# Filler matmuls that keep TensorE busy across the end of the output phase and the start of the expert phase

A Trainium2 kernel in raw Bass, reviewed for correctness before it was run.

## The reference

~~~python
import numpy as np
import jax
import jax.numpy as jnp
def _softmax(x, axis=-1):
    return jax.nn.softmax(x, axis=axis)
def _gelu(x):
    return jax.nn.gelu(x, approximate=True)
def _silu(x):
    return jax.nn.silu(x)
def _sigmoid(x):
    return jax.nn.sigmoid(x)
def _layernorm(x, axis=-1, eps=1e-05):
    m = jnp.mean(x, axis=axis, keepdims=True)
    v = jnp.var(x, axis=axis, keepdims=True)
    return (x - m) / jnp.sqrt(v + eps)
def _scatter_add(tgt, idx, src, axis=0):
    return tgt.at[idx].add(src)
def _segment_sum(src, seg, n):
    return jax.ops.segment_sum(src, seg, n)
kernel_name = 'mk_conv_attn_hybrid_d2_conv_nchw512_r2_44bffa'
def setup_inputs(seed: int=0):
    np.random.seed(seed)
    _w = jnp.asarray
    def _rec_inputs():
        import jax
        import jax.numpy as jnp
        _gk = jax.random.key(seed)
        x = 7.22e-05 + 1 * jax.random.normal(jax.random.fold_in(_gk, 1), (4, 256, 32, 32), jnp.float32)
        return x
    x = _rec_inputs()
    def _L0_conv_setup():
        import jax, jax.numpy as jnp
        import numpy as np
        C = 256
        C8 = C // 8
        key = jax.random.key(seed)
        kx, kq, kk, kv = jax.random.split(key, 4)
        x = jax.random.normal(kx, (4, C, 32, 32), dtype=jnp.float32)
        wq = jax.random.normal(kq, (C8, C), dtype=jnp.float32) * (1.0 / np.sqrt(C))
        wk = jax.random.normal(kk, (C8, C), dtype=jnp.float32) * (1.0 / np.sqrt(C))
        wv = jax.random.normal(kv, (C, C), dtype=jnp.float32) * (1.0 / np.sqrt(C))
        gamma = jnp.full((1,), 0.1, dtype=jnp.float32)
        return {'x': x, 'wq': wq, 'wk': wk, 'wv': wv, 'gamma': gamma}
    _L0_conv_all = _L0_conv_setup()
    _L0_conv_in = {k: v for k, v in _L0_conv_all.items() if k in ('wq', 'wk', 'wv', 'gamma')}
    del _L0_conv_all
    def _L1_attn_setup():
        import jax, jax.numpy as jnp
        import numpy as np
        NUM_GROUPS = 32
        NUM_HEADS = 8
        EPS = 1e-05
        key = jax.random.key(seed)
        ks = jax.random.split(key, 4)
        B, N, C = (4, 1024, 256)
        s = 0.02
        return {'x': jax.random.normal(ks[0], (B, N, C), jnp.float32), 'gn_scale': jnp.ones((C,), jnp.float32), 'gn_bias': jnp.zeros((C,), jnp.float32), 'w_qkv': jax.random.normal(ks[1], (C, 3 * C), jnp.float32) * s, 'b_qkv': jnp.zeros((3 * C,), jnp.float32), 'w_proj': jax.random.normal(ks[2], (C, C), jnp.float32) * s, 'b_proj': jnp.zeros((C,), jnp.float32)}
    _L1_attn_all = _L1_attn_setup()
    _L1_attn_in = {k: v for k, v in _L1_attn_all.items() if k in ('gn_scale', 'gn_bias', 'w_qkv', 'b_qkv', 'w_proj', 'b_proj')}
    del _L1_attn_all
    def _L1_ffn_setup():
        import jax, jax.numpy as jnp
        import numpy as np
        E, D, H = (8, 256, 1024)
        B, N = (8, 256)
        key = jax.random.key(seed)
        ks = jax.random.split(key, 4)
        def init(k, shape, fan_in):
            return jax.random.normal(k, shape, jnp.float32) * (1.0 / np.sqrt(fan_in))
        return {'x': jax.random.normal(ks[0], (B, N, D), jnp.float32), 'Wr': init(ks[1], (D, E), D), 'br': jnp.zeros((E,), jnp.float32), 'W1': init(ks[2], (E, D, H), D), 'b1': jnp.zeros((E, H), jnp.float32), 'W2': init(ks[3], (E, H, D), H), 'b2': jnp.zeros((E, D), jnp.float32)}
    _L1_ffn_all = _L1_ffn_setup()
    _L1_ffn_in = {k: v for k, v in _L1_ffn_all.items() if k in ('Wr', 'br', 'W1', 'b1', 'W2', 'b2')}
    del _L1_ffn_all
    return {'x': x, 'L0_conv_wq': _L0_conv_in['wq'], 'L0_conv_wk': _L0_conv_in['wk'], 'L0_conv_wv': _L0_conv_in['wv'], 'L0_conv_gamma': _L0_conv_in['gamma'], 'L1_attn_gn_scale': _L1_attn_in['gn_scale'], 'L1_attn_gn_bias': _L1_attn_in['gn_bias'], 'L1_attn_w_qkv': _L1_attn_in['w_qkv'], 'L1_attn_b_qkv': _L1_attn_in['b_qkv'], 'L1_attn_w_proj': _L1_attn_in['w_proj'], 'L1_attn_b_proj': _L1_attn_in['b_proj'], 'L1_ffn_Wr': _L1_ffn_in['Wr'], 'L1_ffn_br': _L1_ffn_in['br'], 'L1_ffn_W1': _L1_ffn_in['W1'], 'L1_ffn_b1': _L1_ffn_in['b1'], 'L1_ffn_W2': _L1_ffn_in['W2'], 'L1_ffn_b2': _L1_ffn_in['b2']}
def reference(x, L0_conv_wq, L0_conv_wk, L0_conv_wv, L0_conv_gamma, L1_attn_gn_scale, L1_attn_gn_bias, L1_attn_w_qkv, L1_attn_b_qkv, L1_attn_w_proj, L1_attn_b_proj, L1_ffn_Wr, L1_ffn_br, L1_ffn_W1, L1_ffn_b1, L1_ffn_W2, L1_ffn_b2):
    import jax
    import jax.numpy as jnp
    def _L0_conv_ref(x, wq, wk, wv, gamma):
        import jax, jax.numpy as jnp
        import numpy as np
        C = 256
        C8 = C // 8
        b, c, h, w = x.shape
        hw = h * w
        xf = x.reshape(b, c, hw)
        q = jnp.einsum('oc,bcn->bno', wq, xf)
        k = jnp.einsum('oc,bcn->bon', wk, xf)
        v = jnp.einsum('oc,bcn->bon', wv, xf)
        scores = jnp.einsum('bio,boj->bij', q, k)
        attn = jax.nn.softmax(scores, axis=1)
        feats = jnp.einsum('bci,bij->bcj', v, attn)
        feats = feats.reshape(b, c, h, w)
        return gamma * feats + x
    def _L1_attn_ref(x, gn_scale, gn_bias, w_qkv, b_qkv, w_proj, b_proj):
        import jax, jax.numpy as jnp
        import numpy as np
        NUM_GROUPS = 32
        NUM_HEADS = 8
        EPS = 1e-05
        B, N, C = x.shape
        G = NUM_GROUPS
        H = NUM_HEADS
        d = C // H
        xg = x.reshape(B, N, G, C // G)
        mean = xg.mean(axis=(1, 3), keepdims=True)
        var = xg.var(axis=(1, 3), keepdims=True)
        h = ((xg - mean) * jax.lax.rsqrt(var + EPS)).reshape(B, N, C)
        h = h * gn_scale + gn_bias
        qkv = h @ w_qkv + b_qkv
        qkv = qkv.reshape(B, N, H, 3, d)
        q, k, v = (qkv[..., 0, :], qkv[..., 1, :], qkv[..., 2, :])
        scores = jnp.einsum('bnhd,bmhd->bhnm', q, k) * (1.0 / np.sqrt(d)).astype(x.dtype)
        attn = jax.nn.softmax(scores, axis=-1)
        vals = jnp.einsum('bhnm,bmhd->bnhd', attn, v).reshape(B, N, C)
        out = vals @ w_proj + b_proj
        return out + x
    def _L1_ffn_ref(x, Wr, br, W1, b1, W2, b2):
        import jax, jax.numpy as jnp
        import numpy as np
        E, D, H = (8, 256, 1024)
        B, N = (8, 256)
        b, n, d = x.shape
        xt = x.reshape(-1, d)
        route_prob = jax.nn.softmax(xt.astype(jnp.float32) @ Wr + br, axis=-1)
        routes = jnp.argmax(route_prob, axis=-1)
        p_max = jnp.max(route_prob, axis=-1)
        def expert_step(acc, inp):
            w1, bb1, w2, bb2, e = inp
            h = jax.nn.gelu(xt @ w1 + bb1, approximate=False)
            y = h @ w2 + bb2
            return (acc + y * (routes == e)[:, None].astype(y.dtype), None)
        out, _ = jax.lax.scan(expert_step, jnp.zeros_like(xt), (W1, b1, W2, b2, jnp.arange(E)))
        out = out * (p_max / jax.lax.stop_gradient(p_max))[:, None]
        return out.reshape(b, n, d)
    def _gn(v, G=32, eps=1e-05):
        B_, C_, H_, W_ = v.shape
        g = v.reshape(B_, G, C_ // G, H_, W_)
        m = jnp.mean(g, axis=(2, 3, 4), keepdims=True)
        s = jnp.var(g, axis=(2, 3, 4), keepdims=True)
        return ((g - m) / jnp.sqrt(s + eps)).reshape(v.shape)
    def _ln_c(v, eps=1e-06):
        m = jnp.mean(v, axis=1, keepdims=True)
        s = jnp.var(v, axis=1, keepdims=True)
        return (v - m) / jnp.sqrt(s + eps)
    def _ln_t(v, eps=1e-05):
        m = jnp.mean(v, axis=-1, keepdims=True)
        s = jnp.var(v, axis=-1, keepdims=True)
        return (v - m) / jnp.sqrt(s + eps)
    def _to_tokens(v):
        B_, C_, H_, W_ = v.shape
        return v.reshape(B_, C_, H_ * W_).transpose(0, 2, 1)
    def _from_tokens(t, like):
        B_, C_, H_, W_ = like.shape
        return t.transpose(0, 2, 1).reshape(B_, C_, H_, W_)
    x = _L0_conv_ref(x, L0_conv_wq, L0_conv_wk, L0_conv_wv, L0_conv_gamma)
    t = _to_tokens(x)
    t = t + _L1_attn_ref(_ln_t(t), L1_attn_gn_scale, L1_attn_gn_bias, L1_attn_w_qkv, L1_attn_b_qkv, L1_attn_w_proj, L1_attn_b_proj)
    t = t + _L1_ffn_ref(_ln_t(t), L1_ffn_Wr, L1_ffn_br, L1_ffn_W1, L1_ffn_b1, L1_ffn_W2, L1_ffn_b2)
    x = _from_tokens(t, x)
    return x
_drawn_inputs = setup_inputs
def setup_inputs(seed=0):
    import zlib
    import numpy as np
    out = dict(_drawn_inputs(seed))
    spreads = {'L1_attn_gn_scale': (1.0, 0.6),
     'L1_attn_gn_bias': (0.0, 0.277),
     'L1_attn_b_qkv': (0.0, 0.1),
     'L1_attn_b_proj': (0.0, 0.1),
     'L1_ffn_br': (0.0, 0.1),
     'L1_ffn_b1': (0.0, 0.1),
     'L1_ffn_b2': (0.0, 0.1)}
    factors = {'L1_attn_w_qkv': 2.874}
    for name, (base, spread) in spreads.items():
        noise = np.random.default_rng([zlib.crc32(name.encode()), seed]).standard_normal(out[name].shape)
        drawn = base * np.exp(spread * noise) if base else spread * noise
        out[name] = jnp.asarray(drawn.astype(out[name].dtype))
    for name, factor in factors.items():
        out[name] = (out[name] * factor).astype(out[name].dtype)
    return out
~~~

## The kernel before

This version passed the check below.

Parts that the change does not touch are left out, as marked.

~~~python
from contextlib import ExitStack
import numpy as np
import concourse.bass as bass
from concourse import mybir
F32 = mybir.dt.float32
F32R = mybir.dt.float32r
I32 = mybir.dt.int32
ALU = mybir.AluOpType
ACT = mybir.ActivationFunctionType
AX = mybir.AxisListType
P = 128
B, C, N = 4, 256, 1024
CT = C // P
NB = N // P
HALF = 512
D = 32
NH = C // D
HG = P // D
GROUPS = 32
E, H = 8, 1024
KC = H // P
TB = B * NB
TILES = TB + E - 1
REGION = TB * P + P
QUARTER = N // 4
ADDED = 6
STACK = 3 * D
ROWS = STACK + 2
LN_EPS, GN_EPS = 1e-5, 1e-5
SCALE = float(1.0 / np.sqrt(D))
RSQRT_SEED = float(0x5F3759DF)
# ... lines 32 to 55 left out
class Phase:
    def __init__(self, nc, ctx, tag):
        self.nc, self.ctx, self.tag = nc, ctx, tag
    def sb(self, name, shape, dt=F32):
        return self.ctx.enter_context(self.nc.sbuf_tensor(self.tag + name, shape, dt))
    def ps(self, name, shape):
        return self.ctx.enter_context(self.nc.psum_tensor(self.tag + name, shape, F32))
    def sems(self, *names):
        got = [self.ctx.enter_context(self.nc.semaphore(self.tag + n)) for n in names]
# ... lines 65 to 75 left out
def moments(nc, st, mv, bst, pause):
    st.wait()
    nc.vector.memset(pause[:, :], 0.0)
    for j in range(NB):
        st.did(nc.vector.bn_aggr(mv[:, j, :], bst[:, j, :]))
def turn(nc, dst, blocks, ident):
    for j in range(NB):
        last = nc.tensor.transpose(dst[:, j // 4, j % 4 * P:(j % 4 + 1) * P], blocks(j), ident[:, :])
# ... lines 84 to 91 left out
SLOTS = HG
LEAD = 2 * NB - 2
EARLY = 2
STACK_DMAS = 7
class Heads:
# ... lines 97 to 108 left out
    def sb(self, name, shape, dt=F32):
        return self.memory.enter_context(self.nc.sbuf_tensor("s_" + name, shape, dt, side="right"))
# ... lines 111 to 125 left out
    def maxima(self, pe, ps_m, g, s, nb, first=False):
        n_st, m_st = self.stk[s]
        for half in range(2):
            if not first:
                pe.wait_ge(self.v_max, 2 * g + half - 1)
            self.nc.tensor.matmul(ps_m[:, half, :], n_st[0:STACK, nb * P:(nb + 1) * P],
                                  m_st[0:STACK, half * HALF:(half + 1) * HALF], start=True, stop=True).then_inc(self.pe_max, 1)
    def block_max(self, dve, ps_m, g, k, nb):
        for half in range(2):
            dve.wait_ge(self.pe_max, 2 * g + half + 1)
            self.nc.vector.tensor_reduce(self.nmax[k][:, nb, half:half + 1], ps_m[:, half, :], AX.X, ALU.max,
                                         negate=True).then_inc(self.v_max, 1)
    def least(self, dve, t, j, first=False):
        h, nm = SLOTS * t + j, self.nmax[j % 2]
# ... lines 140 to 142 left out
        self.nc.vector.tensor_reduce(self.nmaxes[:, :], nm[:, :, :], AX.X, ALU.min).then_inc(self.v_mh, 1)
    def max_turn(self, pe, dst, ident, t, j):
        pe.wait_ge(self.v_mh, SLOTS * t + j + 1)
        self.nc.tensor.transpose(dst[0:NB, 0:P], self.nmaxes[:, :], ident[:, :]).then_inc(self.pe_maxt, 1)
    def row_hi(self, act, src, t, j, first=False):
        act.wait_ge(self.pe_maxt, SLOTS * t + j + 1)
# ... lines 149 to 159 left out
def conv_phase(nc, io, keep, hd):
    with ExitStack() as ctx:
# ... lines 162 to 206 left out
        PIECES = 4
        HEAD_BLOCKS = (2, 2, 2, 2, 2, 1, 1, 1, 1)
# ... lines 209 to 219 left out
        with nc.Block() as block:
# ... lines 221 to 307 left out
            def _(act):
# ... lines 309 to 332 left out
                def heads_in(b):
# ... lines 334 to 342 left out
                    for it in range(4):
                        if b == B - 1 and it == 3:
                            hd.row_hi(act, ps_v[:, 0, :], 0, 0, first=True)
                        act.wait_ge(pe_qk1, 4 * b + it + 1)
                        if b or it >= 2:
# ... lines 348 to 366 left out
                heads_in(B - 1)
            @block.tensor
            def _(pe):
                def project(b):
# ... lines 371 to 376 left out
                    for half in range(2):
                        if b == 0 and half == 1:
                            pe.wait_ge(xc_in, 16)
                        for t in range(CT):
                            last = nc.tensor.matmul(ps_m[0:2 * D, half, :], w_qk0[:, t, :],
                                                    x_c[:, t, half * HALF:(half + 1) * HALF], start=(t == 0), stop=(t == CT - 1))
                    last.then_inc(pe_qk0, 1)
                def values_piece(b, n):
# ... lines 385 to 391 left out
                    for j in range(2):
                        for t in range(CT):
                            last = nc.tensor.matmul(ps_v[:, n % 2, j * C:(j + 1) * C],
                                                    x_c[:, t, (2 * n + j) * P:(2 * n + j + 1) * P], w_v0[:, t, :],
                                                    start=(t == 0), stop=(t == CT - 1))
                    last.then_inc(pe_v0, 1)
                def maxima(b, nb):
# ... lines 399 to 401 left out
                    for half in range(2):
                        if b + nb:
                            pe.wait_ge(v_max, 2 * (b * NB + nb) + half - 1)
                        nc.tensor.matmul(ps_m[:, half, :], n_st[0:STACK, nb * P:(nb + 1) * P],
                                         m_st[0:STACK, half * HALF:(half + 1) * HALF], start=True, stop=True).then_inc(pe_max, 1)
                def max_turn(b):
                    pe.wait_ge(v_split, b + 1)
                    if b == 0:
                        pe.wait_ge(a_v0, PIECES)
                    else:
                        pe.wait_ge(v_res0, NB * b - 1)
                    nc.tensor.transpose(turned_max, raw(msplit[:, :]), ident[:, :]).then_inc(pe_maxt, 1)
                def scores(b, m):
                    n_st, m_st = stk[b % 2]
# ... lines 416 to 423 left out
                    for half in range(2):
                        last = nc.tensor.matmul(ps_e[m % 2][:, half, :], m_st[:, m * P:(m + 1) * P],
                                                n_st[:, half * HALF:(half + 1) * HALF], start=True, stop=True)
                    last.then_inc(pe_exp, 1)
                def outputs(b, j):
# ... lines 429 to 435 left out
                    for m in range(NB):
                        last = nc.tensor.matmul(ps_v[:, j % 2, 0:C + 1], expd[:, m, j * P:(j + 1) * P],
                                                val[b % 2][:, m, :], start=(m == 0), stop=(m == NB - 1))
                    last.then_inc(pe_pv0, 1)
                def norms(b, part):
                    if part == 0:
                        pe.wait_ge(v_ln, b + 1)
                        for t in range(CT):
                            turn(nc, ps_e[t], lambda j: lnt[:, j, t * P:(t + 1) * P], ident).then_inc(pe_lnt, 1)
                    else:
                        if b + 2 < B:
# ... lines 447 to 449 left out
                        pe.wait_ge(*((v_gst, 2 * b + 2), (v_gdev, b + 1))[part - 1])
                        nc.tensor.matmul(sums, gmat[:, :], (mvc[:, :, 0], gw[:, :])[part - 1], start=True, stop=True).then_inc(pe_gn, 1)
                        pe.wait_ge(v_sums, 2 * b + part)
                def heads_qk(b, it):
# ... lines 454 to 459 left out
                    for i, (w, h) in enumerate(products):
                        if i == 2 and it == 0:
                            pe.wait_ge(v_hlo, 2 * b + 2)
                        for half in range(2):
                            for t in range(CT):
                                last = nc.tensor.matmul(ps_e[it % 2][:, half, :], w_qk1s[w][:, t, it, :],
                                                        h[:, t, half * HALF:(half + 1) * HALF],
                                                        start=(i == 0 and t == 0), stop=(i == 2 and t == CT - 1))
                    last.then_inc(pe_qk1, 1)
                def heads_v(b, q):
                    pe.wait_ge(v_lo, 4 * b + 3 + q)
                    for j in range(4):
                        toks = slice((4 * q + j) * P, (4 * q + j + 1) * P)
                        products = [(h[:, t, toks], w_v1s[w][:, t, :]) for h, w in ((h_hi, 0), (h_hi, 1), (h_lo, 0)) for t in range(CT)]
                        for i, (h, w) in enumerate(products):
                            last = nc.tensor.matmul(ps_e[q][:, j // 2, j % 2 * C:(j % 2 + 1) * C], h, w,
                                                    start=(i == 0), stop=(i == len(products) - 1))
                    last.then_inc(pe_v1, 1)
# ... lines 478 to 514 left out
                for i, (part, n) in enumerate(last_image):
# ... lines 516 to 523 left out
                    if (part, n) == (heads_qk, 2):
                        pe.wait_ge(v_res0, NB * B)
                        hd.max_turn(pe, ps_v[:, 0, :], ident, 0, 0)
            @block.vector
            def _(dve):
# ... lines 529 to 538 left out
                def block_max(b, nb):
                    for half in range(2):
                        dve.wait_ge(pe_max, 2 * (b * NB + nb) + half + 1)
                        nc.vector.tensor_reduce(nmax[b % 2][:, nb, half:half + 1], ps_m[:, half, :], AX.X, ALU.max,
                                                negate=True).then_inc(v_max, 1)
                def split_max(b):
                    dve.wait_ge(v_max, 2 * (b * NB + NB))
# ... lines 546 to 656 left out
                for i, (part, n) in enumerate(last_image):
                    part(B - 1, n)
                    first = sum(HEAD_BLOCKS[:i])
                    for g in range(first, first + HEAD_BLOCKS[i]):
# ... lines 661 to 663 left out
                        if g == NB - 1:
                            hd.least(dve, 0, 0, first=True)
                    if (part, n) == (heads_qk, 2):
                        hd.row_lo(dve, ps_v[:, 0, :], 0, 0)
def head_phase(nc, io, keep, sems, hd):
    with ExitStack() as ctx:
        ph = Phase(nc, ctx, "h_")
        sb, ps, sem = ph.sb, ph.ps, ph.sems
        HEADS = B * NH
        ident, ones = keep["ident"], sb("ones", [P, D])
        hd.slots(range(EARLY, SLOTS))
        stk, vh = hd.stk, hd.vh
# ... lines 676 to 680 left out
        rc8 = [sb(f"rc8{k}", [P, 4, 2]) for k in range(2)]
        ps_m, ps_e = keep["ps_v0"], [keep["ps_v1"], ps("ps_e1", [P, 2, HALF])]
        ps_o = [ps(f"ps_o{k}", [P, HALF]) for k in range(2)]
        stack_in, maxrow_in = hd.stack_in, hd.maxrow_in
        ones_in = sem("ones_in")
# ... lines 686 to 695 left out
        def stream(eng, head):
            head(0, 0, first=True)
            with eng.Fori(0, HEADS // SLOTS - 1) as t:
                for j in range(1, SLOTS + 1):
# ... lines 700 to 702 left out
        with nc.Block() as block:
# ... lines 704 to 754 left out
            def _(act):
# ... lines 756 to 779 left out
                outputs(HEADS // SLOTS - 1, SLOTS - 1)
            @block.tensor
            def _(pe):
                nc.tensor.transpose(ps_o[1][:, 0:P], ident[:, :], ident[:, :]).then_inc(pe_ot, 1)
                nc.tensor.transpose(ps_o[1][:, 0:P], ident[:, :], ident[:, :]).then_inc(pe_sum, 1)
                def scores(s, m):
                    n_st, m_st = stk[s]
                    for half in range(2):
                        last = nc.tensor.matmul(ps_e[m % 2][:, half, :], m_st[:, m * P:(m + 1) * P],
                                                n_st[:, half * HALF:(half + 1) * HALF], start=True, stop=True)
                    last.then_inc(pe_exp, 1)
                def outputs(t, j):
                    pe.wait_ge(a_o, SLOTS * t + j + 1)
                    for q in range(4):
                        last = nc.tensor.transpose(ps_o[j % 2][:, q * P:(q + 1) * P], osum[:, q * P:(q + 1) * P], ident[:, :])
                    last.then_inc(pe_ot, 1)
                def values(j, m):
                    for q in range(4):
                        mm = nc.tensor.matmul(ps_o[j % 2][q * D:(q + 1) * D, 0:QUARTER], vh[j % SLOTS][:, m, :],
                                              expd[:, m, q * QUARTER:(q + 1) * QUARTER], start=(m == 0), stop=(m == NB - 1))
                    if m < ADDED:
                        mm.then_inc(pe_pv, 1)
                def sums(j, e, done, last=False):
                    for q in range(4):
                        mm = nc.tensor.matmul(ps_o[j % 2][q * D:(q + 1) * D, QUARTER:2 * QUARTER], ones[:, :],
                                              e[:, q * QUARTER:(q + 1) * QUARTER], start=False, stop=last, skip_group_check=True)
                    mm.then_inc(done, 1)
                def tail(j):
# ... lines 808 to 816 left out
                def turn_vals(i):
                    pe.wait_ge(*((sems["a_vt"], i) if i else (hd.v_max, 2 * NB * HEADS)))
                    turn(nc, ps_m, lambda j: vals_t[:, i, j, :], ident).then_inc(sems["pe_vt"], 1)
                def project(q):
                    if q == 0:
# ... lines 822 to 824 left out
                def all_sums(t, j):
                    pe.wait_ge(g_add, (ADDED - 1) * (SLOTS * t + j + 1))
                    sums(j, added[j % 2], pe_sum, last=True)
                def head(t, j, first=False, left=SLOTS):
                    h = SLOTS * t + j
# ... lines 830 to 843 left out
                    for c in range(NB // 2):
# ... lines 845 to 852 left out
                        if c == 0:
# ... lines 854 to 856 left out
                            if left >= 1:
                                hd.max_turn(pe, ps_o[j % 2], ident, t, j + 1)
                        else:
                            if c == 1:
# ... lines 861 to 907 left out
TABLE_CONSTS = (("expert_no", [P, E]), ("region", [P, E]), ("steps128", [P, TB]), ("tile_no", [P, TILES]))
READY_IMAGES = 2
READY = READY_IMAGES * NB - (E - 1)
SCANNED = 1
class Schedule:
    def __init__(self, nc, ctx):
        def sb(name, shape, dt=F32):
            return ctx.enter_context(nc.sbuf_tensor("tab_" + name, shape, dt))
        self.nc = nc
        self.v_step, self.v_experts, self.v_start = (ctx.enter_context(nc.semaphore(n)) for n in
# ... lines 918 to 962 left out
        step(vec.tensor_scalar(end[:, :], ntile[:, :], -1.0, 0.0, ALU.add, ALU.max))
        step(vec.tensor_tensor(tiled2, tiled, over_t(end[:, :]), ALU.min))
        step(vec.scalar_tensor_tensor(tiled, tiled2, float(P), over_t(rows[:, :]), ALU.mult, ALU.add))
        step(vec.tensor_tensor(tiled2, over_e(texp), over_t(keep["expert_no"][:, :]), ALU.is_equal))
        step(vec.tensor_tensor(tiled, tiled, tiled2, ALU.mult))
        step(vec.tensor_reduce(start, tiled, AX.X, ALU.add))
        vec.tensor_copy(self.start_i[:, first:first + n], start).then_inc(self.v_start, 1)
    def early(self, dve, keep, have):
        self.tiles_of(dve, self.full, have, keep, full=True)
        self.scan(dve, self.full)
        self.place(dve, self.full, keep["region"], keep, 0, READY)
        step, vec = self.stepped(dve), self.nc.vector
        step(vec.tensor_scalar(self.used[:, :], self.base[SCANNED][:, :], -1.0, float(READY), ALU.mult, ALU.add))
        step(vec.tensor_scalar(self.used[:, :], self.used[:, :], 0.0, None, ALU.max))
        step(vec.tensor_tensor(self.used[:, :], self.used[:, :], self.full[:, :], ALU.min))
    def late(self, dve, keep, have, part):
        if part:
            self.place(dve, self.ntile, self.rows, keep, READY, TILES - READY)
            return
        self.tiles_of(dve, self.ntile, have, keep, full=False)
        step, vec = self.stepped(dve), self.nc.vector
        step(vec.tensor_tensor(self.ntile[:, :], self.ntile[:, :], self.used[:, :], ALU.subtract))
        step(vec.scalar_tensor_tensor(self.rows[:, :], self.used[:, :], float(P), keep["region"][:, :], ALU.mult, ALU.add))
        self.scan(dve, self.ntile)
OUTPUT_CONSTS = 8
def rows_out(pool, io, keep, sems, b, which=range(NB)):
    done = sems["last_scattered" if b == B - 1 else "ready_scattered" if b < READY_IMAGES else "scattered"]
    for i in (b * NB + j for j in which):
        pool.indirect_dma_start(io["xs_scr"][:, :], bass.IndirectOffsetOnAxis(ap=keep["pos"][:, i:i + 1], axis=0),
                                keep["lnt"][:, i, :], None).then_inc(done, 16)
def first_weights(keep):
    both = keep["lnt"][:, :, :].rearrange("p t c -> p (t c)")
    return [both[:, k * CT * H:(k + 1) * CT * H].rearrange("p (t h) -> p t h", h=H) for k in range(2)]
def output_phase(nc, io, keep, sems):
    with ExitStack() as ctx:
        ph = Phase(nc, ctx, "c_")
        sb, ps, sem = ph.sb, ph.ps, ph.sems
        ident, b_rt, w_pr, w_rt, vals_t, lnt = (keep[n] for n in ("ident", "b_rt", "w_pr", "w_rt", "vals_t", "lnt"))
        token_id, before, allones, expert_rev = (keep[n] for n in ("token_id", "before", "allones", "expert_rev"))
        logits = sb("logits", [P, NB, E])
        onehot, work, work2 = sb("onehot", [P, NB, E]), sb("work", [P, NB, E]), sb("work2", [P, NB, E])
        top, pos_f = sb("top", [P, NB]), sb("pos_f", [P, NB])
        pos, prior = keep["pos"], keep["prior"]
        vals_c, l2_c, lg = keep["vals_c"], sb("l2_c", [P, CT, N]), sb("lg", [P, QUARTER])
        keep["res2"], keep["res3"] = sb("res2", [P, NB, C]), sb("res3", [P, NB, C])
        res = [keep[f"res{b}"] for b in range(B)]
        bst, mv = sb("bst", [P, NB, 6]), sb("mv", [P, NB, 2])
        pause = sb("pause", [P, 1])
        var, tmp = sb("var", [P, NB]), sb("tmp", [P, NB])
        rstd, shift = [sb(f"rstd{k}", [P, NB]) for k in range(2)], [sb(f"shift{k}", [P, NB]) for k in range(2)]
        ps_v = [keep[f"ps_v{k}"] for k in range(2)]
        ps_l = [ps(f"ps_l{k}", [P, HALF]) for k in range(2)]
        ps_r = ps("ps_r", [P, HALF])
        ps_k = ps("ps_k", [P, 2, NB, E])
        t_stored, g_ids = sem("t_stored", "g_ids")
        v_onehot, pe_count = sem("v_onehot", "pe_count")
        consts_in, res_in = sems["consts_in"], [sems[f"res_in{b}"] for b in range(B)]
        pe_vt, pe_pr, a_vt = sems["pe_vt"], sems["pe_pr"], sems["a_vt"]
        pe_l2t, pe_rt, pe_rtt = sem("pe_l2t", "pe_rt", "pe_rtt")
        a_ln, a_l2t, a_rt = sem("a_ln", "a_l2t", "a_rt")
        v_step, v_res1, v_shift, v_rt = sem("v_step", "v_res1", "v_shift", "v_rt")
        all_consts = 16 * OUTPUT_CONSTS
        with nc.Block() as block:
            @block.sync
            def _(sp):
                for b in range(2, B):
                    res_load(sp, io, keep, sems, b)
                for b in range(B):
                    sp.wait_ge(v_res1, 2 * b + 2)
                    sp.dma_start(io["t_scr"][b * N:(b + 1) * N, :].rearrange("(j p) c -> p j c", p=P), res[b][:, :, :]).then_inc(t_stored, 16)
                    if b == 1:
                        sp.wait_ge(t_stored, 32)
                        sp.wait_ge(a_ln, 2)
                        sp.dma_start(keep["res0"][:, :, :], io["b2"].partition_broadcast(P)).then_inc(sems["bias_in"], 16)
                table = keep["schedule"]
                sp.wait_ge(sems["ready_scattered"], 16 * READY_IMAGES * NB)
                sp.wait_ge(table.v_experts, 1)
                for k, w1 in enumerate(first_weights(keep)):
                    e = sp.value_load(table.texp_i[0:1, k:k + 1], min_val=0, max_val=E - 1)
                    sp.dma_start(w1, io["w1"][bass.ds(e, 1)].rearrange("o (t p) m -> p (o t) m", p=P)).then_inc(sems[f"w1_in{k}"], 16)
                sp.wait_ge(table.v_start, 1)
                for k in range(2):
                    row = sp.value_load(table.start_i[0:1, k:k + 1], min_val=0, max_val=E * REGION - P)
                    if k:
                        sp.wait_ge(sems["xs_in"], 16)
                    sp.dma_start(keep["xs"][k][:, :], io["xs_scr"][bass.ds(row, P), :]).then_inc(sems["xs_in"], 16)
                sp.wait_ge(t_stored, 16 * B)
# ... lines 1050 to 1058 left out
            def _(act):
# ... lines 1060 to 1084 left out
                for b in range(B):
# ... lines 1086 to 1091 left out
                    if b + 2 < B:
                        values(b + 2, 1)
            @block.tensor
            def _(pe):
                pe.wait_ge(consts_in, all_consts)
                def turn_vals(b, t):
                    pe.wait_ge(v_res1, CT * (b - 1) + t + 1)
                    turn(nc, ps_v[t], lambda j: vals_t[:, CT * b + t, j, :], ident).then_inc(pe_vt, 1)
                def project(b, q):
                    pe.wait_ge(a_vt, CT * b + CT)
                    by_token(nc, ps_v[q], vals_c, w_pr, q).then_inc(pe_pr, 1)
                def turn_norm(b, half):
                    n = 2 * b + half
                    pe.wait_ge(a_ln, n + 1)
                    for t in range(CT):
                        if n:
                            pe.wait_ge(a_l2t, 2 * n + t - 1)
                        for j in range(4):
                            last = nc.tensor.transpose(ps_l[t][:, j * P:(j + 1) * P],
                                                       lnt[:, b * NB + 4 * half + j, t * P:(t + 1) * P], ident[:, :])
                        last.then_inc(pe_l2t, 1)
                def route(b):
# ... lines 1114 to 1116 left out
                    for t in range(CT):
                        for q in range(4):
                            last = nc.tensor.matmul(ps_r[q * D:(q + 1) * D, 0:QUARTER], w_rt[:, t, :],
                                                    l2_c[:, t, q * QUARTER:(q + 1) * QUARTER], start=(t == 0), stop=(t == CT - 1))
                    last.then_inc(pe_rt, 1)
                def turn_route(b):
                    pe.wait_ge(a_rt, b + 1)
                    for a in range(2):
                        last = nc.tensor.transpose(ps_r[:, QUARTER + a * P:QUARTER + (a + 1) * P], lg[:, a * P:(a + 1) * P], ident[:, :])
                    last.then_inc(pe_rtt, 1)
                def count(b):
                    oh = onehot[:, :, :].rearrange("p t e -> p (t e)")
                    pe.wait_ge(v_onehot, b + 1)
                    for n, w in enumerate((before, allones)):
                        last = nc.tensor.matmul(ps_k[:, n, :, :].rearrange("p t e -> p (t e)"), w[:, :], oh, start=True, stop=True)
                    last.then_inc(pe_count, 1)
                for t in range(CT):
                    turn_vals(1, t)
                for b in range(B):
                    if b + 1 < B:
                        project(b + 1, 0)
                    if b:
                        count(b - 1)
                    turn_norm(b, 0)
                    if b + 1 < B:
                        project(b + 1, 1)
                    turn_norm(b, 1)
                    if b + 2 < B:
                        turn_vals(b + 2, 0)
                    route(b)
                    if b + 2 < B:
                        turn_vals(b + 2, 1)
                    turn_route(b)
                count(B - 1)
            @block.vector
            def _(dve):
                dve.wait_ge(consts_in, all_consts)
                st = Steps(dve, v_step)
                def step(ins):
                    st.did(ins)
                    st.wait()
                over_e = lambda ap: ap.rearrange("p (t o) -> p t o", o=1).to_broadcast([P, NB, E])
                def residual(b, q):
                    if q == 0:
                        dve.wait_ge(res_in[b], 16)
                    dve.wait_ge(pe_pr, 2 * b + q + 1)
                    half = res[b][:, 4 * q:4 * q + 4, :]
                    nc.vector.tensor_tensor(half, flat(ps_v[q]).rearrange("p (j c) -> p j c", c=C), half, ALU.add).then_inc(v_res1, 1)
                    dve.wait_ge(v_res1, 2 * b + q + 1)
                def statistics(b, q):
                    for j in range(4 * q, 4 * q + 4):
                        st.did(nc.vector.bn_stats(bst[:, j, :], res[b][:, j, :]))
                def scale(b):
                    k = b % 2
                    moments(nc, st, mv, bst, pause)
                    st.wait()
                    step(nc.vector.tensor_scalar(var[:, :], mv[:, :, 1], LN_EPS, None, ALU.add))
                    if b >= 2:
                        dve.wait_ge(a_ln, 2 * (b - 1))
                    rsqrt(nc, st, rstd[k][:, :], var[:, :], tmp[:, :])
                    nc.vector.scalar_tensor_tensor(shift[k][:, :], mv[:, :, 0], -1.0, rstd[k][:, :], ALU.mult, ALU.mult).then_inc(v_shift, 1)
                def router(b):
                    dve.wait_ge(pe_rtt, b + 1)
                    nc.vector.tensor_tensor(logits[:, :, :].rearrange("p (q a) e -> p q a e", a=2),
                                            ps_r[:, QUARTER:HALF].rearrange("p (a q x) -> p q a x", a=2, x=D)[:, :, :, 0:E],
                                            b_rt[:, :].rearrange("p (o u e) -> p o u e", o=1, u=1).to_broadcast([P, 4, 2, E]),
                                            ALU.add).then_inc(v_rt, 1)
                    dve.wait_ge(v_rt, b + 1)
# ... lines 1185 to 1190 left out
                def positions(b):
                    dve.wait_ge(pe_count, b + 1)
                    first = b * NB
                    for j in range(first, first + NB):
                        step(nc.vector.tensor_tensor(prior[:, j + 1, :], ps_k[:, 1, j - first, :], prior[:, j, :], ALU.add))
                    step(nc.vector.tensor_tensor(work[:, :, :], ps_k[:, 0, :, :], prior[:, first:first + NB, :], ALU.add))
                    step(nc.vector.tensor_tensor(work2[:, :, :], work[:, :, :], onehot[:, :, :], ALU.mult))
                    step(nc.vector.tensor_reduce(pos_f[:, :], work2[:, :, :], AX.X, ALU.add))
# ... lines 1199 to 1219 left out
def expert_phase(nc, io, keep, sems):
    with ExitStack() as ctx:
        def sb(name, shape, dt=F32):
            return ctx.enter_context(nc.sbuf_tensor(name, shape, dt))
        def ps(name, shape):
            return ctx.enter_context(nc.psum_tensor(name, shape, F32))
        def sem(name):
            return ctx.enter_context(nc.semaphore(name))
        w2, prior = keep["w2"], keep["prior"]
        ident = keep["ident"]
        b1_t, b2_all = keep["b1_t"], keep["res0"]
        pad_pos = sb("pad_pos", [P, E], I32)
# ... lines 1232 to 1237 left out
        t_rows, pause = sb("t_rows", [P, C]), sb("pause", [P, 5])
        ps_h = [ps(f"ps_h{k}", [P, 2, HALF]) for k in range(2)]
        ps_x, ps_y = ps("ps_x", [P, HALF]), ps("ps_y", [P, HALF])
        consts_in, bias_in = sems["table_in"], sems["bias_in"]
        scattered, last_scattered = sems["scattered"], sems["last_scattered"]
# ... lines 1243 to 1251 left out
        PAIRS = (TILES - 3) // 2
        EARLY_PAIRS = (READY - 3) // 2
# ... lines 1254 to 1265 left out
        with nc.Block() as block:
# ... lines 1267 to 1348 left out
            def _(dve):
# ... lines 1350 to 1363 left out
                def result(i, first=False):
# ... lines 1365 to 1371 left out
                    dve.wait_ge(v_rows, i + 1)
                    nc.vector.tensor_tensor(ys[:, :], ps_y[:, 0:C], t_rows[:, :], ALU.add).then_inc(v_ys, 1)
                def tile(i, parity=0, first=False, next_tile=True, ahead=True):
                    if next_tile:
                        biased(i + 1, 1 - parity)
# ... lines 1377 to 1383 left out
                tokens(1)
                tile(0, first=True)
                for n in range(2):
                    schedule.late(dve, keep, prior[:, TB, :], n)
# ... lines 1388 to 1391 left out
                ends(tile)
            @block.tensor
            def _(pe):
                pe.wait_ge(consts_in, all_consts)
                pe.wait_ge(sems["w_in"], 16 * E)
                def tokens(i, k):
                    pe.wait_ge(xs_in, 16 * i + 16)
                    for t in range(CT):
                        last = nc.tensor.transpose(ps_x[:, t * P:(t + 1) * P], xs[k][:, t * P:(t + 1) * P], ident[:, :])
                    last.then_inc(pe_xs, 1)
                def first_layer(i, k, nth, first=False):
                    pe.wait_ge(w1_in[k], 16 * nth)
                    if not first:
                        pe.wait_ge(a_gelu, i - 1)
                    pe.wait_ge(v_xs, i + 1)
                    for c in range(KC):
                        for t in range(CT):
                            last = nc.tensor.matmul(ps_h[k][:, c // 4, c % 4 * P:(c % 4 + 1) * P], w1_now[k][:, t, c * P:(c + 1) * P],
                                                    xs_c[:, t, :], start=(t == 0), stop=(t == CT - 1))
                    last.then_inc(pe_hid, 1)
                def second_layer(i, k, first=False):
                    e = pe.value_load(texp_i[0:1, bass.ds(i, 1)], min_val=0, max_val=E - 1)
                    if not first:
                        pe.wait_ge(v_ys, i)
                    pe.wait_ge(a_gelu, i + 1)
                    for c in range(KC):
                        last = nc.tensor.matmul(ps_y[:, 0:C], hid_t[k][:, c, :],
                                                w2[:, bass.ds(e, 1), c, :].rearrange("p o n -> p (o n)"),
                                                start=(c == 0), stop=(c == KC - 1))
                    last.then_inc(pe_ys, 1)
                def tile(i, parity=0, nth=1, first=False, next_tile=True, ahead=True):
                    if next_tile:
                        first_layer(i + 1, 1 - parity, nth, first)
                    if ahead:
                        tokens(i + 2, parity)
                    second_layer(i, parity, first)
                tokens(0, 0)
                pe.wait_ge(v_experts, 1)
                first_layer(0, 0, 1, first=True)
                tokens(1, 1)
                tile(0, first=True)
                for some in ((0, EARLY_PAIRS), (EARLY_PAIRS, PAIRS)):
                    if some[0]:
                        pe.wait_ge(v_experts, 2)
                    with pe.Fori(*some) as p:
                        tile(2 * p + 1, parity=1, nth=p + 2)
                        tile(2 * p + 2, nth=p + 2)
                tile(TILES - 2, parity=1, nth=TILES // 2 + 1, ahead=False)
                tile(TILES - 1, next_tile=False, ahead=False)
            @block.scalar
            def _(act):
                def gelu(i, k, first=False):
                    act.wait_ge(v_biased, i + 1)
                    if not first:
                        act.wait_ge(pe_ys, i - 1)
                    nc.scalar.activation(hid_t[k].rearrange("p k n -> p (k n)"), flat(ps_h[k]), ACT.Gelu).then_inc(a_gelu, 1)
                def tile(i, parity=0, first=False, next_tile=True, ahead=True):
                    if next_tile:
                        gelu(i + 1, 1 - parity, first)
                act.wait_ge(v_experts, 1)
                pad_rows(act, range(E // 2, E))
                gelu(0, 0, first=True)
                tile(0, first=True)
                pairs(act, tile, 0, PAIRS)
                ends(tile)
def program(nc, io):
    for n, shape in (("qk_scr", [2, 2, B * NH, D, N]),
                     ("v_scr", [P, B * NH, NB * D]), ("r_scr", [B, N, C]), ("t_scr", [B * N + P, C]), ("xs_scr", [E * REGION, C + 1])):
        io[n] = nc.dram_tensor(n, shape, F32, kind="Internal").ap()
    with ExitStack() as ctx:
        def kept(names):
            return {n: ctx.enter_context(nc.sbuf_tensor(n, shape, F32)) for n, shape in names}
        keep = kept((("ident", [P, P]), ("res0", [P, NB, C])))
        during_heads = ctx.enter_context(ExitStack())
        heads = Heads(nc, ctx, during_heads)
        conv_phase(nc, io, keep, heads)
        sems = {n: ctx.enter_context(nc.semaphore(n)) for n in (
# ... lines 1469 to 1475 left out
        for k in range(2):
            keep[f"ps_v{k}"] = until_experts.enter_context(nc.psum_tensor(f"ps_v{k}", [P, 2, HALF], F32))
        keep["token_id"] = ctx.enter_context(nc.sbuf_tensor("token_id", [P, TB], I32))
# ... lines 1479 to 1481 left out
        keep["xs"] = [ctx.enter_context(nc.sbuf_tensor(f"xs{k}", [P, C + 1], F32)) for k in range(2)]
        keep.update(kept((("lnt", [P, TB, C + 1]),)))
        keep["pos"] = ctx.enter_context(nc.sbuf_tensor("pos", [P, TB], I32))
# ... lines 1485 to 1487 left out
def kernel(**inputs):
# ... lines 1489 to 1498 left out
    arrays = {
# ... lines 1500 to 1508 left out
        "w1": get("L1_ffn_W1"), "b1_t": get("L1_ffn_b1").reshape(E, KC, P).transpose(2, 0, 1), "w2": get("L1_ffn_W2").reshape(E, KC, P, C).transpose(0, 2, 1, 3).reshape(E, P, KC * C), "b2": get("L1_ffn_b2"),
        "ident": _np.eye(P, dtype=f),
        "gmat": (part[:, None] // (C // GROUPS) == part[None, :] // (C // GROUPS)).astype(f) / f(C // GROUPS),
        "before": (part[:, None] < part[None, :]).astype(f), "allones": _np.ones((P, P), f),
        "expert_rev": _np.tile(_np.arange(E, 0, -1, dtype=f), (P, 1)),
        "expert_no": _np.tile(_np.arange(E, dtype=f), (P, 1)), "region": _np.tile(_np.arange(E, dtype=f) * REGION, (P, 1)),
        "steps128": _np.tile(_np.arange(TB, dtype=f) * P, (P, 1)),
        "token_id": (part[:, None] + P * _np.arange(TB)[None, :]).astype(_np.int32),
        "pad_id": (B * N + part[:, None]).astype(_np.int32),
        "tile_no": _np.tile(_np.arange(TILES, dtype=f), (P, 1)),
# ... lines 1519 to 1521 left out
    for name, a in arrays.items():
        a = _np.ascontiguousarray(a)
        feed[f"in_{name}"] = a
        io[name] = nc.dram_tensor(f"in_{name}", a.shape, _mybir.dt.from_np(a.dtype), kind="ExternalInput").ap()
    io["out"] = nc.dram_tensor("out_tokens", (B * N + P, C), F32, kind="ExternalOutput").ap()
# ... lines 1527 to 1531 left out
~~~

## The change

TensorE's clock drops after a few microseconds without work, so the change fills its idle stretches around the hand-over to the expert phase with matmuls whose results nobody uses. A helper `keep_running` multiplies the identity by itself into PSUM, and no engine reads the products. The output phase issues 18 of them after the last count, into two extra planes added to `ps_k`. The expert phase issues 3 and then 6 into `ps_y`, before its first real result is written there.

~~~diff
--- before.py
+++ after.py
@@ -992,8 +992,11 @@
                                 keep["lnt"][:, i, :], None).then_inc(done, 16)
 def first_weights(keep):
     both = keep["lnt"][:, :, :].rearrange("p t c -> p (t c)")
     return [both[:, k * CT * H:(k + 1) * CT * H].rearrange("p (t h) -> p t h", h=H) for k in range(2)]
+def keep_running(nc, unread, ident, n):
+    for _ in range(n):
+        nc.tensor.matmul(unread, ident[:, :], ident[:, :], start=True, stop=True)
 def output_phase(nc, io, keep, sems):
     with ExitStack() as ctx:
         ph = Phase(nc, ctx, "c_")
         sb, ps, sem = ph.sb, ph.ps, ph.sems
@@ -1012,9 +1015,9 @@
         rstd, shift = [sb(f"rstd{k}", [P, NB]) for k in range(2)], [sb(f"shift{k}", [P, NB]) for k in range(2)]
         ps_v = [keep[f"ps_v{k}"] for k in range(2)]
         ps_l = [ps(f"ps_l{k}", [P, HALF]) for k in range(2)]
         ps_r = ps("ps_r", [P, HALF])
-        ps_k = ps("ps_k", [P, 2, NB, E])
+        ps_k = ps("ps_k", [P, 4, NB, E])
         t_stored, g_ids = sem("t_stored", "g_ids")
         v_onehot, pe_count = sem("v_onehot", "pe_count")
         consts_in, res_in = sems["consts_in"], [sems[f"res_in{b}"] for b in range(B)]
         pe_vt, pe_pr, a_vt = sems["pe_vt"], sems["pe_pr"], sems["a_vt"]
@@ -1147,8 +1150,9 @@
                     if b + 2 < B:
                         turn_vals(b + 2, 1)
                     turn_route(b)
                 count(B - 1)
+                keep_running(nc, ps_k[:, 2:4, :, :].rearrange("p n t e -> p (n t e)"), ident, 18)
             @block.vector
             def _(dve):
                 dve.wait_ge(consts_in, all_consts)
                 st = Steps(dve, v_step)
@@ -1425,11 +1429,13 @@
                     if ahead:
                         tokens(i + 2, parity)
                     second_layer(i, parity, first)
                 tokens(0, 0)
+                keep_running(nc, ps_y[:, 0:P], ident, 3)
                 pe.wait_ge(v_experts, 1)
                 first_layer(0, 0, 1, first=True)
                 tokens(1, 1)
+                keep_running(nc, ps_y[:, 0:P], ident, 6)
                 tile(0, first=True)
                 for some in ((0, EARLY_PAIRS), (EARLY_PAIRS, PAIRS)):
                     if some[0]:
                         pe.wait_ge(v_experts, 2)
~~~

## The check

The check is the build for the chip, then a run in the instruction-level simulator with its race detector on. The run must end, and the outputs must be finite and agree with the reference within bounds. The ways it can end:

A. it passes
B. a data race: two accesses to the same memory (SBUF, PSUM or DRAM) that nothing orders, a PSUM bank conflict among them
C. a semaphore race: a wait that different increments can meet, or an increment or clear that is not ordered with a wait and can change what the wait sees
D. deadlock or hang: instructions wait on each other for ever, whether the build finds the cycle, the simulator stops, or the run times out
E. NaN or inf turns up in an output or on the way
F. wrong values: finite, but they differ from the reference by more than the check allows
G. a read of memory that was never written or still holds another tile's data, or an access out of bounds
H. the build refuses the kernel: no space, an operand or instruction that the hardware rules do not allow, or a check of the builder such as low-precision accumulation
I. the chip stops the program with an error

## The review, before the run

**Shapes and space.** `ps_k[:, 2:4, :, :]` flattens to 2·8·8 = 128 columns, which matches the 128 columns of `ident`. `ps_k` grows from 512 to 1024 bytes per partition. The output phase holds `ps_v0` and `ps_v1` (2 banks each), `ps_l0`, `ps_l1`, `ps_r` and `ps_k`, which is 8 banks. The larger `ps_k` still fits in its one 2 KiB bank, so the build should not run out of PSUM. Operands are fp32 and the output is fp32 PSUM.

**Semaphores.** `keep_running` has no `then_inc` and no wait. Every count stays as it was, so no wait can be met early and no new cycle arises. TensorE only reaches the end of its block later.

**`ident`.** It is kept for the whole program and only read here. Both phases bind it from `keep`.

**Expert phase, `ps_y`.** The 3 and 6 fillers write `ps_y[:, 0:P]`. The shown reader is `result`, which adds `ps_y[:, 0:C]` into `ys`, and its data come from `second_layer`, which increments `pe_ys`. Both filler groups precede the first `second_layer` in TensorE's program order. That layer begins with `start=(c == 0)`, so it overwrites the fillers. Matmuls complete in order, so the write-after-write is safe. No shown engine reads this bank before the first `pe_ys`. `ps_x`, filled by `tokens(0, 0)` and read by VectorE around then, is a separate bank.

**Numerics.** The products are identity values, finite, and never read. `start=True` clears written-bits over the bank but leaves data alone. Both matmuls of `count(B - 1)` are complete groups by then, so the planes 0 and 1 keep their values.

**Output phase, `ps_k`.** This place deserves the least trust. `count(B - 1)` ends with `last.then_inc(pe_count, 1)`, which brings `pe_count` to 4. TensorE goes straight on to 18 matmuls into planes 2 and 3, with nothing to wait for. That same increment releases VectorE in `positions(B - 1)` through `dve.wait_ge(pe_count, b + 1)`. VectorE then runs eight chained steps reading `ps_k[:, 1, j - first, :]` and one reading `ps_k[:, 0, :, :]`.

The bytes are disjoint: reads lie in columns 0–127 and writes in columns 128–255. The bank is not disjoint. All 256 columns are one 1024-byte stretch of a single 2 KiB bank, and both sides touch all 128 partitions, hence all four quadrants. The Trainium skill's page "PSUM — Partial Sum Buffer" states that a TensorE write and a VectorE read of the same bank and quadrant collide even at disjoint columns. It says they must be ordered by bank, not by address.

For earlier images this did not arise. `count(b)` waits on `v_onehot`, and after each earlier count TensorE's next work goes to `ps_l`, `ps_v` or `ps_r`. In the last image no semaphore tells TensorE that VectorE has finished with `ps_k`. The overlap is certain in time too: the first fillers follow the releasing matmul directly, and nine dependent VectorE reads outlast them. A wait after the reads of `positions(B - 1)`, or a target in a bank already drained such as `ps_l`, would have closed this.

The one escape is a race detector that compares PSUM accesses by byte address only. In that case nothing overlaps and the outputs are unchanged. The visible older code does not settle this. It does alternate banks where two engines work at once (`ps_m[:, half, :]`, `ps_v[:, j % 2, ...]`, `ps_e[m % 2]`), which fits a bank-level rule.

Chances: A 27, B 66, C 1, D 1, E 1, F 1, G 1, H 1, I 1.

Forecast: B.

## The result

The version failed with a data race.

~~~text
PsumBankConflict: PSUM bank conflict (core 0): DVE READ(c_ps_k) and the earlier PE WRITE(c_ps_k) both use PSUM bank 7, partitions 0-31, and nothing orders them: the earlier instruction is PE instruction #3787 and engine DVE is only synchronized with PE instructions through #3778. Two engines may not access one 2048-byte PSUM bank within the same 32-partition quadrant at the same time, reads included and whether or not their bytes overlap (here partitions 0-127 on PE and 0-127 on DVE): the bank is one single-ported RAM per partition and the hardware does not arbitrate. On trn2 the NEFF runs to completion and NRT reports TRAINIUM_NC_ERROR_TYPE_PSUM_COLLISION (NRT_EXEC_COMPLETED_WITH_ERR, code 1004), a colliding read can return corrupted data and a colliding Activation or DVE write is mostly dropped; measured for every pairing of a PE write, an Activation read or write and a DVE read or write in one block, clean across quadrants and across banks. Order the two with a semaphore wait, or put them on different banks. (neuron-cc's scheduler fences such pairs, in a pass concourse does not run; Tile serializes the accesses to each PSUM bank.)
Prior Instruction I-5859 :  PE Matmult out=[dt.float32@c_ps_k_set+128:[[256, 128], [1, 128]]] in=[dt.float32@ident_set:[[128, 128], [1, 128]], dt.float32@ident_set:[[128, 128], [1, 128]]] start_tensor_calc=True stop_tensor_calc=True tile_size=(128, 128) tile_position=(0, 0) 
Current Instruction I-6259 : DVE TensorTensor wait:S[c_pe_count]>=4 out=[dt.float32@prior_set+200:[[264, 128], [1, 8]]] in=[dt.float32@c_ps_k_set+64:[[256, 128], [1, 8]], dt.float32@prior_set+192:[[264, 128], [1, 8]]] op=AluOpType.add  update:S[c_v_step]++1
~~~

## The repair

A later version passed the same check. Against the failing version:

~~~diff
--- before.py
+++ after.py
@@ -1010,19 +1010,19 @@
         keep["res2"], keep["res3"] = sb("res2", [P, NB, C]), sb("res3", [P, NB, C])
         res = [keep[f"res{b}"] for b in range(B)]
         bst, mv = sb("bst", [P, NB, 6]), sb("mv", [P, NB, 2])
         pause = sb("pause", [P, 1])
         var, tmp = sb("var", [P, NB]), sb("tmp", [P, NB])
         rstd, shift = [sb(f"rstd{k}", [P, NB]) for k in range(2)], [sb(f"shift{k}", [P, NB]) for k in range(2)]
         ps_v = [keep[f"ps_v{k}"] for k in range(2)]
         ps_l = [ps(f"ps_l{k}", [P, HALF]) for k in range(2)]
         ps_r = ps("ps_r", [P, HALF])
-        ps_k = ps("ps_k", [P, 4, NB, E])
+        ps_k = ps("ps_k", [P, 2, NB, E])
         t_stored, g_ids = sem("t_stored", "g_ids")
         v_onehot, pe_count = sem("v_onehot", "pe_count")
         consts_in, res_in = sems["consts_in"], [sems[f"res_in{b}"] for b in range(B)]
         pe_vt, pe_pr, a_vt = sems["pe_vt"], sems["pe_pr"], sems["a_vt"]
         pe_l2t, pe_rt, pe_rtt = sem("pe_l2t", "pe_rt", "pe_rtt")
         a_ln, a_l2t, a_rt = sem("a_ln", "a_l2t", "a_rt")
         v_step, v_res1, v_shift, v_rt = sem("v_step", "v_res1", "v_shift", "v_rt")
         all_consts = 16 * OUTPUT_CONSTS
         with nc.Block() as block:
@@ -1145,19 +1145,19 @@
                         project(b + 1, 1)
                     turn_norm(b, 1)
                     if b + 2 < B:
                         turn_vals(b + 2, 0)
                     route(b)
                     if b + 2 < B:
                         turn_vals(b + 2, 1)
                     turn_route(b)
                 count(B - 1)
-                keep_running(nc, ps_k[:, 2:4, :, :].rearrange("p n t e -> p (n t e)"), ident, 18)
+                keep_running(nc, ps_l[0][:, 0:P], ident, 18)
             @block.vector
             def _(dve):
                 dve.wait_ge(consts_in, all_consts)
                 st = Steps(dve, v_step)
                 def step(ins):
                     st.did(ins)
                     st.wait()
                 over_e = lambda ap: ap.rearrange("p (t o) -> p t o", o=1).to_broadcast([P, NB, E])
                 def residual(b, q):
~~~

## Which parts matter

Each of these was run through the same check:

- only the part of the repair at lines 1019 to 1019 (from `ps_k = ps("ps_k", [P, 4, NB, E])`) of the failing version: was refused by the build ("IndexError: slice (Some(2), Some(4), None) for dimension 1 is out of range [0, 2] for [128, 2, 8, 8] /   line 1533, in kernel: program(nc, io) /   line 1491, in program: output_phase(nc, io, keep, sems)")
- only the part of the repair at lines 1154 to 1154 (from `keep_running(nc, ps_k[:, 2:4, :, :].rearrange("p n t e -> p (n t e)"),`) of the failing version: passed the check

## Why

The fault is the new line at the end of the output phase's TensorE program: `keep_running(nc, ps_k[:, 2:4, :, :].rearrange("p n t e -> p (n t e)"), ident, 18)`. It directly follows `count(B - 1)`, and no wait stands between the two.

`ps_k` was grown to `[P, 4, NB, E]`. One plane is 8·8 = 64 fp32 columns, so planes 0 and 1 are columns 0–127 and planes 2 and 3 are columns 128–255. The whole tensor is 1024 bytes per partition and stays inside one 2 KiB bank, which the tool calls bank 7.

The last matmul of `count(B - 1)` brings `pe_count` to 4. That increment meets `dve.wait_ge(pe_count, b + 1)` for b = 3 in `positions`. VectorE then starts eight chained additions that read `ps_k[:, 1, j - first, :]`, followed by one read of `ps_k[:, 0, :, :]`. TensorE meanwhile goes on to the 18 fillers. `pe_count` orders the count before the reads. Nothing orders the fillers against the reads.

The message matches this. The PE output is `c_ps_k_set+128` with 128 columns, which is planes 2 and 3. The DVE input is `c_ps_k_set+64` with 8 columns, which is plane 1, block 0. The other operands fix the trip: `prior` is read at offset 192 = 24·8 and written at 200 = 25·8, so j = 24, the first j of b = 3. The instruction carries `wait:S[c_pe_count]>=4`. So the very first of the nine reads was refused. VectorE was known to be behind PE instruction #3778 only, and the clashing write is #3787. The bytes do not overlap, but the bank and the quadrants are the same.

The version before the change passed because `count(B - 1)` was the last TensorE work of that block. Nothing in that block wrote the bank after the increment that released VectorE.

The repair changes two lines, and the runs of the parts separate them. The change at line 1154, to `keep_running(nc, ps_l[0][:, 0:P], ident, 18)`, passed the check alone. It is the whole cure. The fillers now write another bank, so the reads of `ps_k` and the filler writes no longer share one. The conflict is removed, not hidden from the checker. `ps_l[0]` was last written by `turn_norm(B - 1, 1)`. That its reader has finished before the fillers start must rest on waits in lines left out; the passing run supports it.

The change at line 1019, returning `ps_k` to two planes, only tidies up. Alone it was refused by the build, since the old filler call still slices planes 2 to 4 of a tensor that has two.

The fillers in the expert phase, into `ps_y[:, 0:P]`, have nothing to do with the fault. The repair leaves them as they are, and the repaired version passes.

A wait for VectorE's last read of `ps_k` before the fillers should also order the pair (not run). It would hold TensorE idle while the nine reads run, which is part of the stretch the fillers are meant to fill.

The evidence does not settle how far the two streams would overlap in time, nor whether the fillers speed anything up.

## On a chip

It could do harm on a chip as well: the Trainium skill's page "PSUM — Partial Sum Buffer" reports that a TensorE write and a VectorE read that meet in one bank and quadrant raise an error (status 1004) even at disjoint columns, and that a colliding read mostly gets wrong data. The tool message names the same error and says that such a read can return corrupted data. Here the reads feed `prior` and the token positions, so a corrupted read could spoil the routing. No run on a chip is shown, so whether the two meet in the same cycles there is not settled.

## The review in hindsight

The review was right, in letter and in cause. The step that decided it was to separate bytes from banks: "The bytes are disjoint" and then "The bank is not disjoint", together with the observation that the increment which releases VectorE is the last thing TensorE signals before the fillers. It also named `ps_l` as a bank that would do, which is where the repair put the fillers.

One claim went further than the code allows. "The overlap is certain in time too" rests on no timing. What the lines show, and what the tool reports, is that nothing orders the pair. That alone was enough for the forecast.

The 27 left for A came from doubt about whether the race detector works by bank or by byte; the message answers that it works by bank and quadrant.

## What to carry to other kernels

When work is added whose result nobody reads, check its destination by PSUM bank and 32-partition quadrant, not by columns: spare columns beside live data can lie in the same bank, as they do here. Look at the semaphore increments before the added work, above all the last, ask which engines they release, and see whether any of those may still read or write the bank being written. Disjoint bytes do not order the pair; look for a semaphore wait that covers the other engines' last accesses to that bank. Check too that no accumulation group is open there, since a matmul with `start=True` clears the written-bits over the whole bank in the quadrants it writes.
